# A change to a kernel

A Trainium2 kernel in raw Bass. Each change is traced through the code before it is run; then its result is given, and at the end why.

## The inputs

From the reference program:

~~~python
kernel_name = 'mk_vit_tower_d1_tok_img256_r4_ecae91'
~~~

The reference program's inputs, by name, type and shape:

~~~text
x: float32 [32, 64, 64, 1]
L0_tok_p_w: float32 [3, 32]
L0_tok_p_b: float32 [32]
L0_tok_fw1: float32 [4, 32, 32, 12, 12, 2]
L0_tok_fw2: float32 [4, 32, 32, 12, 12, 2]
L0_tok_w_w: float32 [4, 32, 32]
L0_tok_w_b: float32 [4, 32]
L0_tok_bn_g: float32 [4, 32]
L0_tok_bn_b: float32 [4, 32]
L0_tok_q_w: float32 [32, 1]
L0_tok_q_b: float32 [1]
L0_attn_W_qkv: float32 [192, 64]
L0_attn_b_qkv: float32 [192]
L0_attn_kln_w: float32 [16, 1, 4]
L0_attn_kln_b: float32 [16, 1, 4]
L0_attn_vln_w: float32 [16, 1, 4]
L0_attn_vln_b: float32 [16, 1, 4]
L0_attn_W_proj: float32 [64, 64]
L0_attn_b_proj: float32 [64]
L0_ffn_Wr: float32 [64, 64]
L0_ffn_br: float32 [64]
L0_ffn_W1: float32 [64, 64, 128]
L0_ffn_b1: float32 [64, 128]
L0_ffn_W2: float32 [64, 128, 64]
L0_ffn_b2: float32 [64, 64]
~~~

## The kernel

This version passes the check below. Parts that the changes do not touch are left out, as marked.

~~~python
import concourse.bass as bass
from concourse import mybir
from contextlib import ExitStack
import numpy as np
B, S, CH, LAYERS = 32, 64, 32, 4
QG, JN = 4, 8
KX, KY = 24, 12
KG = KX // QG
GM = KG * KY * 2
NPIX = S * S
CW = 512
NC = NPIX // CW
YF = KY * 2
XB = 4
EPS = 1e-5
# ... lines 16 to 21 stand in the diff
    y, ky = np.arange(S, dtype=f), np.arange(KY, dtype=f)
    kx = np.array(list(range(12)) + list(range(52, 64)), dtype=f)
    cy, sy = np.cos(two_pi * np.outer(y, ky)), np.sin(two_pi * np.outer(y, ky))
# ... lines 25 to 28 left out
    fyw = np.zeros((QG, 32, 2, 2, 16), f)
# ... lines 30 to 33 left out
    txs = np.zeros((QG, 32, 2, 2, S), f)
# ... lines 35 to 37 left out
    tyx = np.zeros((2, 2, 2, 4, QG, 2, S), f)
# ... lines 39 to 65 left out
    out = dict(tri=tri, pid=pid, fxs=fxs.reshape(128, 128), fyw=fyw.reshape(128, 64), txs=txs.reshape(128, 256), tyx=tyx.reshape(128, 128),
               ident=np.eye(128), avg=avg, grid=grid, mask=mask, iota=iota,
               f1=f1.reshape(128, 96), f2=f2.reshape(128, 24), gs=gs.reshape(12, GM), tyl=tyl.reshape(128, 128), txl=txl.reshape(128, 256))
    return {k: np.ascontiguousarray(v.astype(np.float32)) for k, v in out.items()}
def vit_tower(nc, x, lift_w, fw, w_w, scales, q_w, q_b, W_qkv, b_qkv, kln_w, kln_b, vln_w, vln_b,
# ... lines 71 to 77 left out
    with ctx:
        def sb(name, shape, dt=fp32):
            return ctx.enter_context(nc.sbuf_tensor(name, shape, dt))
        def sem(name):
            return ctx.enter_context(nc.semaphore(name))
        big = sb("big", [128, JN, NPIX])
        pool_ = sb("pool", [128, 18432])
        modes, work = pool_[:, 0:9216], pool_[:, 9216:18432]
        spec = pool_[:, 3072:9216].rearrange("p (k x b) -> p k x b", k=6, x=32)
        wslot = [pool_[:, n:n + 1536] for n in (0, 1536, 9216, 10752)]
        vt = pool_[:, 9216:15360].rearrange("p (s n) -> p s n", s=3)
        dx = pool_[:, 15360:17408].rearrange("p (q c f) -> p q c f", q=QG, c=16)
        ysp = pool_[:, 12288:18432].rearrange("p (k r c b) -> p k r c b", k=3, r=2, c=CH)
        zt = pool_[:, 3072:11264].rearrange("p (s x n) -> p s x n", s=2, x=32)
        stats = pool_[:, 11264:11648].rearrange("p (n s) -> p n s", s=6)
        pix = pool_[:, 0:2048].rearrange("p (s n) -> p s n", s=2)
# ... lines 94 to 101 left out
        wlate = [pool_[:, n:n + 1536] for n in (9216, 10752, 12288, 13824)]
        wlast = [pool_[:, 0:1536], pool_[:, 1536:3072]] + wlate
        vlow = [pool_[:, n:n + 1024] for n in (15360, 16384, 1536, 10752, 12288, 13824)]
# ... lines 105 to 110 stand in the diff
        flat = big[:, :, :].rearrange("p j n -> p (j n)")
        pos = [0]
        def tail(n, rows=128):
            pos[0] += n
            return flat[0:rows, pos[0] - n:pos[0]]
        TT = 16
# ... lines 117 to 123 left out
        mx, ixf, gate = tail(128), tail(128), tail(64)
        acc = tail(1024)
        first, second, chosen = tail(1024), tail(1024), tail(512).bitcast(bf16)
        before = tail(17 * 64)
        pos_ = xc[:, 0:1024]
        ntile, base = tail(64), tail(64)
# ... lines 130 to 136 stand in the diff
        ysel = [gl, lg]
        assert pos[0] <= JN * NPIX
        wpos = [0]
        def tailw(n, rows):
            wpos[0] += n
            return modes[0:rows, wpos[0] - n:wpos[0]]
# ... lines 143 to 145 left out
        w2_all = [pool_[:, 9216 + n * 64:9280 + n * 64] for n in range(EXPERTS)]
        w1_all = [pool_[:, 13312 + n * 128:13440 + n * 128] for n in range(EXPERTS // 2)]
        w2_all += [modes[:, 1024 + n * 65:1088 + n * 65] for n in range(SLOT_TILES - EXPERTS)]
        w1_all += [modes[:, 3104 + n * 128:3232 + n * 128] for n in range((SLOT_TILES - EXPERTS) // 2)]
        w12 = modes[:, 1024:3104].rearrange("p (n c) -> p n c", c=65)
        b1_first = modes[:, 5152:5216]
        b1_all = [b1_first[:, n:n + 1] for n in range(EXPERTS)] + [w12[:, n, 64:65] for n in range(SLOT_TILES - EXPERTS)]
        qscaled = sb("qscaled", [128, 32])
        shift = pool_[:, 12032:12160]
# ... lines 155 to 158 left out
        slot = sb("slot", [128, 32], mybir.dt.uint32)
# ... lines 160 to 162 left out
        ident, avg = sb("ident", [128, 128]), sb("avg", [128, 128])
        liftt = sb("liftt", [128, 32])
        params = sb("params", [128, LAYERS, PCOLS])
        cur = sb("cur", [128, PCOLS])
        spare = params[:, 0:3, :].rearrange("p l n -> p (l n)")
# ... lines 168 to 174 stand in the diff
        qcol = sb("qcol", [128, 32])
        qb2 = sb("qb", [128, 2])
        qb, qbias = qb2[:, 0:1], qb2[:, 1:2]
        banks = ctx.enter_context(nc.psum_tensor("banks", [128, 4096], fp32))
        pairs = [banks[:, n * 1024:(n + 1) * 1024] for n in range(4)]
        PA, PB, PC, PD = [[p[:, 0:512], p[:, 512:1024]] for p in pairs]
# ... lines 181 to 194 left out
        marks_set = sem("marks_set")
        wl_in = [sem(f"wl_in{n}") for n in range(4)]
        g_done, gs_ready, t1_full, t1_taken, ex_full = (sem("g_done"), sem("gs_ready"), sem("t1_full"), sem("t1_taken"),
# ... lines 198 to 204 stand in the diff
        stat_done = sem("stat_done")
        bn_chain, bn_mm, bn_sq, bn_done = sem("bn_chain"), sem("bn_mm"), sem("bn_sq"), sem("bn_done")
        pool_past, dve_past, pe_past = sem("pool_past"), sem("dve_past"), sem("pe_past")
        out_sent, q_prep = sem("out_sent"), sem("q_prep")
# ... lines 209 to 211 left out
        var_ready, std_ready, sq_ready = sem("var_ready"), sem("std_ready"), sem("sq_ready")
        kv_full, q_full, qt_ready, kv_taken, kv_ready = (sem("kv_full"), sem("q_full"), sem("qt_ready"),
                                                         sem("kv_taken"), sem("kv_ready"))
        kvm_full, kvm_ready, att_full, rt_ready = sem("kvm_full"), sem("kvm_ready"), sem("att_full"), sem("rt_ready")
        proj_full, gelu_ready, lg_full = sem("proj_full"), sem("gelu_ready"), sem("lg_full")
        dif_ready, exp_ready, comb_ready = sem("dif_ready"), sem("exp_ready"), sem("comb_ready")
        ct_full, ct_ready, bias_full = sem("ct_full"), sem("ct_ready"), sem("bias_full")
        slots_zeroed, chosen_ready, tot_full = sem("slots_zeroed"), sem("chosen_ready"), sem("tot_full")
        texf_ready, texr_full, texp_ready, slot_ready = (sem("texf_ready"), sem("texr_full"), sem("texp_ready"),
# ... lines 221 to 231 stand in the diff
        CL = CI + CF
        M_XY, M_Z = 1024, 0
        STEPS = 6
        GROUPS = SLOT_TILES // 4
        NFIRST = 16 * (4 + QG)
        NCONST = 16 * (5 * QG + 5 + 1)
        XJ = 16 * QG
        block = ctx.enter_context(nc.Block())
        @block.sync
        def _(sp):
# ... lines 242 to 250 left out
            sp.dma_start(ident[:, :], c_ident).then_inc(first_in, 16)
# ... lines 252 to 287 left out
            for dst, src in ((fxs, c_fxs), (fyw, c_fyw), (txs, c_txs), (tyx, c_tyx), (avg, c_avg)):
                sp.dma_start(dst[:, :], src).then_inc(consts_in, 16)
# ... lines 290 to 317 left out
            sp.dma_start(wlt, w_last).then_inc(low_in, 16)
            sp.dma_start(tyl, c_tyl).then_inc(low_in, 16)
            sp.wait_ge(v_full, 5)
            sp.dma_start(txl, c_txl).then_inc(low_in, 16)
            sp.wait_ge(bn_done, LAYERS)
            for dst, src in ((wqkv[0:64, :], W_qkv), (wqkv[64:65, :], b_qkv.rearrange("(a n) -> a n", a=1)),
# ... lines 324 to 326 left out
                sp.dma_start(dst, src).then_inc(tail_in, 16)
            for n, src in enumerate((kln_w, vln_w, kln_b, vln_b)):
                sp.dma_start(lnwb[:, n * 64:(n + 1) * 64],
                             src.rearrange("h (a o) d -> a (h o d)", a=1).broadcast_to([128, 64])).then_inc(tail_in, 16)
            pv = pixels_out.rearrange("(q j) (h r n) -> r q j h n", q=QG, h=2, r=4)
            for j in range(JN):
                sp.wait_ge(b_free, B0 + LAYERS * BL - BF + j * 2 + 4)
                for r in range(4):
                    sp.dma_start(pv[r][:, j], proj[r * 32:r * 32 + QG, j, :, :]).then_inc(pixels_sent[j // 4], 16)
            for h in range(2):
                sp.wait_ge(pixels_sent[h], 256)
                for q in range(QG):
                    sp.dma_start(res[q * 32:(q + 1) * 32, h * 512:(h + 1) * 512].rearrange("p (j n) -> p j n", j=4),
                                 pixels_out[q * JN + h * 4:q * JN + h * 4 + 4].rearrange("j (xp n) -> xp j n", xp=32)).then_inc(res_in, 16)
            sp.wait_ge(low_full, 1)
            for n in range(4):
                sp.dma_start(pool_[:, 9216 + n * 2048:11264 + n * 2048], w_first[:, n * 2048:(n + 1) * 2048]).then_inc(first_sent, 16)
# ... lines 344 to 368 stand in the diff
            marks += [(g * 32, g * 32 + 32, 14, 1.0 - 2.0 * (g % 2)) for g in range(QG)]
            for n, (r0, r1, c, value) in enumerate(marks):
# ... lines 371 to 378 left out
            nz = SLOT_TILES * 64 // 2
            pool.memset(big[:, 0, 0:nz], 0.0).then_inc(zeroed, 1)
            pool.wait_ge(zeroed, 5)
            for h in range(2):
                pool.dma_start(slots_x[h * SLOT_TILES * 64:(h + 1) * SLOT_TILES * 64, :].rearrange("(p r) n -> p (r n)", p=128),
# ... lines 384 to 387 left out
            for n, (dst, value) in enumerate(fills):
# ... lines 389 to 392 left out
            for k in range(2):
                pool.wait_ge(slot_ready, k + 1)
                for t in range(TT):
                    pool.indirect_dma_start(slots_x, bass.IndirectOffsetOnAxis(ap=slot[:, k * TT + t:k * TT + t + 1], axis=0),
                                            xn[:, t * 64:(t + 1) * 64], None).then_inc(scattered, 16)
            for g in range(GROUPS):
                pool.wait_ge(yg_ready, g + 1)
                pool.dma_start(slots_y[g * 512:(g + 1) * 512, :].rearrange("(k p) n -> p k n", k=4),
# ... lines 401 to 411 stand in the diff
            act.wait_ge(consts_in, NCONST)
            def forward(l):
# ... lines 414 to 421 left out
            def inverse(l):
                def u_out(p, c, a):
                    full, free, P = ((c_full, c_free, PC), (d_full, d_free, PD))[a]
# ... lines 425 to 453 left out
            def mixed_out(k):
                y = vlow[k].rearrange("p (b n) -> p b n", n=32)
                for v in range(2):
                    o = (k % 3) * 1024 + v * 512
                    act.wait_ge(v_taken, 2 * k + v + 1)
                    act.activation(y[:, :, v * 12:v * 12 + 12], banks[:, o:o + 384].rearrange("p (x b) -> p b x", b=B),
                                   ACT.Copy).then_inc(v_copied, 1)
# ... lines 461 to 480 left out
            def xt_out(n):
                for b in range(4):
                    act.wait_ge(xt_full, n * 4 + b + 1)
                    act.activation(xt[0:64, b * 512:(b + 1) * 512], (PB + PC)[b][0:64, :], ACT.Copy).then_inc(xt_ready, 1)
            deviation(1, 1.0, TT)
            xt_out(0)
            for b in range(4):
                act.wait_ge(kv_taken, b + 1)
                act.activation(sq[:, b * 512:(b + 1) * 512], xc[:, b * 512:(b + 1) * 512], ACT.Square).then_inc(sq_ready, 1)
            for b in range(4):
                act.wait_ge(q_full, b + 1)
                act.activation(qt[:, b * 512:(b + 1) * 512], (PC + PD)[b][0:64, :], ACT.Copy).then_inc(qt_ready, 1)
            deviation(2, 1.0 / 3, 512)
            act.preload_act_table(ACT.Gelu)
            for b in range(2):
                act.wait_ge(proj_full, b + 1)
                act.activation(gl[:, b * 512:(b + 1) * 512], PA[b][:, :], ACT.Gelu).then_inc(gelu_ready, 1)
# ... lines 498 to 501 left out
            act.activation(gate[:, 16:32], gate[:, 0:16], ACT.Exp).then_inc(exp_ready, 1)
            def turned(g):
                act.wait_ge(xg_turned, g + 1)
                if g > 1:
                    act.wait_ge(hid_full, g - 1)
                act.activation(xgt[:, g % 2, :], PA[g % 2][:, 0:256], ACT.Copy).then_inc(xgt_ready, 1)
# ... lines 508 to 519 left out
            for g in range(GROUPS):
                if g + 2 < GROUPS:
                    turned(g + 2)
                if g + 1 < GROUPS:
                    if (g + 1) * 4 >= EXPERTS:
                        act.wait_ge(wd_in[g + 1 - EXPERTS // 4], 128)
                    units(g + 1)
        @block.vector
        def _(dve):
            for s, n in ((a_free, 2), (b_free, 2), (c_free, 2), (d_free, 2), (v_free, 4)):
                dve.sem_inc(s, n)
            def forward(l):
# ... lines 532 to 540 left out
                def rows_out(j):
# ... lines 542 to 552 left out
                    dve.sem_inc(dx_ready, 1)
                def spectra_out(j):
# ... lines 555 to 557 left out
                    src = P[:, :].rearrange("p (h n) -> p h n", h=2)[:, :, 0:384].rearrange("p h (m c) -> p m h c", c=16)
                    dst = spec.rearrange("p k x (j q) -> p j q k x", q=QG)[:, j]
                    dve.transpose(dst, src).then_inc(free, 1)
# ... lines 561 to 567 left out
            def mixing(l):
                dve.tensor_copy(cur[:, :], params[:, l, :]).then_inc(cur_ready, 1)
                for n, base in ((1, 1024), (0, 2560), (2, 0)):
                    dve.wait_ge(m_full, 2 * l + 1 + n // 2)
                    P = banks[:, base:base + 1536]
                    src = bass.AP(P.tensor, P.offset, [P.ap[0], [1, 64], [512, 2], [64, 16]])
                    dve.transpose(ysp[:, n].rearrange("p r c b -> p (r c) b"), src).then_inc(m_free, 1)
            def inverse(l):
                def turn(p, h):
# ... lines 577 to 580 left out
                    P = banks[:, 0:2048]
                    src = P.rearrange("p (g k n) -> p n k g", g=QG, k=8)
                    dst = zt[:, p % 2].rearrange("p x (q c) -> p c q x", q=QG)[:, h * 16:(h + 1) * 16]
                    dve.transpose(dst, src).then_inc(z_free, 1)
                def take(p, c, a):
                    dve.wait_ge((c_free, d_free)[a], C0 + l * CL + p * NC + c + 3)
                    src = big[:, 2 * p + a, :].rearrange("p (h k n) -> p k h n", h=2, k=NC)[:, c]
                    dve.bn_stats(stats[:, (2 * p + a) * NC + c, :], src).then_inc(stat_done, 1)
# ... lines 589 to 596 left out
            def norm(l):
                n = [0]
                def step(ins):
                    n[0] += 1
                    ins.then_inc(bn_chain, 1)
                    dve.wait_ge(bn_chain, l * 8 + n[0])
                dve.wait_ge(stat_done, (l + 1) * JN * NC)
                dve.sem_inc(dve_past, 1)
# ... lines 605 to 611 left out
                dve.tensor_scalar(bn[:, 4:5], PD[0][:, 1:2], EPS, None, ALU.add).then_inc(bn_sq, 1)
# ... lines 613 to 618 left out
                dve.sem_inc(bn_done, 1)
            dve.wait_ge(first_in, NFIRST)
            dve.tensor_tensor(lsel.rearrange("p (m c) -> p m c", m=24), liftr.unsqueeze(1).to_broadcast([24, 24, CH]),
                              ident[0:24, 0:24].unsqueeze(2).to_broadcast([24, 24, CH]), ALU.mult).then_inc(lsel_ready, 1)
# ... lines 623 to 628 left out
            dve.tensor_copy(gsum, PD[0][:, 0:GM]).then_inc(d_free, 1)
            for h in range(2):
                dve.wait_ge(c_full, h + 1)
                dve.tensor_copy(xsp[:, h * 384:(h + 1) * 384], PC[h][0:24, 0:384]).then_inc(c_free, 1)
            dve.wait_ge(d_free, 3)
            for k in range(6):
                full, free, P = ((a_full, a_free, pairs[0]), (b_full, b_free, pairs[1]))[k % 2]
                dve.wait_ge(full, 2 + k // 2 + 1)
                src = P[:, :].rearrange("p (h n) -> p h n", h=2)[:, :, 0:384].rearrange("p h (x b) -> p h x b", b=B)
                g = gsum[:, k * KX:(k + 1) * KX].rearrange("p (h x) -> p h x", h=2).unsqueeze(3).to_broadcast([128, 2, 12, B])
                dve.tensor_tensor(spec[:, k, 0:KX, :].rearrange("p (h x) b -> p h x b", h=2), src, g, ALU.add).then_inc(free, 1)
            dve.wait_ge(d_full, 2)
            dve.tensor_copy(lmix, PD[1][:, 0:128]).then_inc(d_free, 1)
            dve.wait_ge(d_free, 4)
            dve.sem_inc(lmix_ready, 1)
# ... lines 644 to 647 left out
            for l in range(1, LAYERS - 1):
# ... lines 649 to 651 left out
                if l == LAYERS - 2:
# ... lines 653 to 655 left out
                    dve.memset(spare[:, 368:389], 0.0).then_inc(col_zero, 1)
# ... lines 657 to 666 left out
            for g in range(QG):
                r = slice(g * 32, (g + 1) * 32)
                dve.tensor_copy(gram[r, :], PD[1][r, (g % 2) * 32:(g % 2 + 1) * 32]).then_inc(gs_ready, 1)
            dve.tensor_scalar(qg, qcol[:, :], cur[:, 129:130], None, ALU.mult)
            def plain_out(k):
                for v in range(2):
# ... lines 673 to 677 left out
                    dve.bn_stats(sx[:, 2 * k + v, :], banks[:, o:o + 384]).then_inc(x_taken, 1)
            def sum_out(k):
                dve.wait_ge(v_full, k + 1)
                for v in range(2):
                    o = (k % 3) * 1024 + v * 512
                    if k == 0 and v == 0:
                        dve.tensor_reduce(col[0][0:32], banks[0:32, 0:32], mybir.AxisListType.X, ALU.add).then_inc(mean_ready, 1)
                    dve.bn_stats(sv[:, 2 * k + v, :], banks[:, o:o + 384]).then_inc(v_taken, 1)
            y0 = pool_[0:64, 0:768].rearrange("p (x b) -> p x b", b=B)
            def line_sums():
                dve.wait_ge(v_copied, 2)
# ... lines 689 to 703 left out
            dve.tensor_tensor(gw.rearrange("p (g o) -> p g o", g=QG), PD[1][0:32, 64:192].rearrange("p (g o) -> p g o", g=QG),
                              cur[0:32, 0:32].unsqueeze(1).to_broadcast([32, QG, 32]), ALU.mult).then_inc(t1_taken, 1)
# ... lines 706 to 727 left out
            then(dve.tensor_tensor(col[8], col[8], PD[1][:, 192:193], ALU.add))
# ... lines 729 to 734 left out
            dve.scalar_tensor_tensor(bn[:, 4:5], PD[0][:, 401:402], K, bn[:, 3:4], ALU.mult, ALU.add).then_inc(bn_sq, 1)
            dve.wait_ge(bn_sq, 2 * LAYERS)
            then(dve.reciprocal(bn[:, 6:7], bn[:, 5:6]))
            dve.tensor_scalar(qs, qg, bn[:, 6:7], None, ALU.mult).then_inc(q_prep, 1)
            then(dve.tensor_tensor(bn[:, 8:9], bn[:, 6:7], cur[:, 129:130], ALU.mult))
            then(dve.tensor_tensor(bn[:, 2:3], bn[:, 2:3], cur[:, 128:129], ALU.add))
            then(dve.tensor_tensor(bn[:, 7:8], bn[:, 2:3], bn[:, 8:9], ALU.mult))
# ... lines 742 to 756 stand in the diff
                            banks[:, 2048:4096].rearrange("p (q n) -> p q n", q=QG)[:, :, 0:256]).then_inc(tl_ready, 1)
            n = [0]
            def step(ins):
                n[0] += 1
                ins.then_inc(tail_chain, 1)
                dve.wait_ge(tail_chain, n[0])
            def spread(a, k):
                return a.unsqueeze(2).to_broadcast([a.shape[0], a.shape[1], k])
            def grouped(a, k):
                return a.rearrange("p (g k) -> p g k", k=k)
            def over_deviation(dst, groups, k):
                step(dve.reciprocal(red3[:, 0:groups], red3[:, 0:groups]))
                step(dve.tensor_tensor(grouped(dst, k), grouped(xc[:, 0:groups * k], k), spread(red3[:, 0:groups], k),
                                       ALU.mult))
            def normalise(src, dst, turn):
                c, w = grouped(xc[:, 0:1024], 64), grouped(sq[:, 0:1024], 64)
                step(dve.tensor_reduce(red[:, 0:TT], grouped(src, 64), mybir.AxisListType.X, ALU.add))
                step(dve.tensor_scalar(red[:, 0:TT], red[:, 0:TT], 1.0 / 64, None, ALU.mult))
# ... lines 775 to 778 left out
                dve.sem_inc(var_ready, 1)
# ... lines 780 to 793 left out
            dve.sem_inc(xn_ready, 1)
            for b in range(4):
                dve.wait_ge(kv_full, b + 1)
                dve.tensor_copy(xc[:, b * 512:(b + 1) * 512], (PA + PB)[b][:, :]).then_inc(kv_taken, 1)
            for b in range(4):
                dve.wait_ge(sq_ready, b + 1)
                step(dve.tensor_reduce(red2[:, b * 128:(b + 1) * 128], grouped(sq[:, b * 512:(b + 1) * 512], 4),
                                       mybir.AxisListType.X, ALU.add))
            dve.sem_inc(var_ready, 1)
# ... lines 803 to 805 left out
            for h in range(2):
                s_, r = slice(h * 1024, (h + 1) * 1024), red3[:, h * 256:(h + 1) * 256]
# ... lines 808 to 813 left out
                dve.sem_inc(kv_ready, 1)
            for q in range(QG):
                dve.wait_ge(kvm_full, q + 1)
                step(dve.tensor_tensor(grouped(kvm[:, q * 512:(q + 1) * 512], 64), grouped((PA + PB)[q][0:64, :], 64),
                                       mask.unsqueeze(1).to_broadcast([64, JN, 64]), ALU.mult))
            dve.sem_inc(kvm_ready, 1)
# ... lines 820 to 824 left out
            dve.wait_ge(gelu_ready, 2)
            step(dve.tensor_tensor(res, res, gl, ALU.add))
            normalise(res, xn, 3)
            dve.sem_inc(xn_ready, 1)
# ... lines 829 to 844 left out
            dve.sem_inc(chosen_ready, 1)
            step(dve.tensor_tensor(gate[:, 0:16], m8[:, :, 1], m8[:, :, 0], ALU.subtract))
            dve.sem_inc(dif_ready, 1)
# ... lines 848 to 866 left out
            dve.sem_inc(texf_ready, 1)
# ... lines 868 to 875 left out
            for n_, hot in enumerate((first, second)):
                step(dve.tensor_tensor(sq[:, 0:1024], pos_, hot, ALU.mult))
                s_ = slice(n_ * TT, (n_ + 1) * TT)
                step(dve.tensor_reduce(slotf[:, s_], grouped(sq[:, 0:1024], 64), mybir.AxisListType.X, ALU.add))
                step(dve.tensor_tensor(slotf[:, s_], slotf[:, s_], e8[:, :, n_], ALU.add))
                dve.tensor_copy(slot[:, s_], slotf[:, s_]).then_inc(slot_ready, 1)
            dve.wait_ge(texr_full, 1)
            dve.tensor_copy(texp[0:1, :], PD[0][0:1, 0:128]).then_inc(texp_ready, 1)
# ... lines 884 to 890 left out
            dve.sem_inc(comb_ready, 1)
# ... lines 892 to 899 left out
            def outputs(g):
                dve.wait_ge(yg_full, g + 1)
                if g > 3:
                    dve.wait_ge(yg_out[g % 4], g // 4 * 16)
                dve.tensor_copy(yg[:, g % 4, :], PC[g % 2][:, 0:256]).then_inc(yg_ready, 1)
            dve.wait_ge(first_sent, 80)
            units(0)
            for g in range(GROUPS):
                if g + 1 < GROUPS:
                    if (g + 1) * 4 >= EXPERTS:
                        dve.wait_ge(wd_in[g + 1 - EXPERTS // 4], 128)
                    units(g + 1)
                outputs(g)
            for b in range(4):
                dve.wait_ge(ct_full, b + 1)
                dve.tensor_copy(ct[:, b * 512:(b + 1) * 512], (PB + PC)[b][0:64, :]).then_inc(ct_ready, 1)
            for b in range(2):
# ... lines 917 to 930 stand in the diff
            for n in range(B // 2):
                P, full = ((PA, a_full), (PB, b_full))[n // 8]
# ... lines 933 to 936 left out
            pe.matmul(PD[0][:, 0:GM], liftg[:, :], gspec, start=True, stop=True).then_inc(d_full, 1)
            pe.wait_ge(a_free, 4)
            pe.wait_ge(b_free, 4)
            for h in range(2):
                for a in range(2):
                    o = a * KX * B + h * 384
                    mm = pe.matmul(PC[h][0:24, 0:384], f2[:, a, :], xk[:, o:o + 384], start=(a == 0), stop=(a == 1))
# ... lines 944 to 946 left out
            for k in range(6):
                full, free, P = ((a_full, a_free, PA), (b_full, b_free, PB))[k % 2]
# ... lines 949 to 957 left out
            def forward(l):
# ... lines 959 to 970 left out
                def rows(j):
# ... lines 972 to 974 left out
                    for h in range(2):
                        for g in range(4):
                            src = vt[:, (2 * j + g % 2) % 3, :].rearrange("p (x h c) -> p h x c", x=32, h=2)
# ... lines 978 to 985 left out
                def columns(j):
# ... lines 987 to 989 left out
                    for r in range(2):
                        for k in range(2):
                            for c in range(2):
                                m = slice(c * 64, (c + 1) * 64)
                                src = dx[m, :, :, r * 16 + k * 6:r * 16 + k * 6 + 6].rearrange("p q c f -> p q f c")
# ... lines 995 to 1036 left out
            def inverse(l, first):
                base = C0 + l * CL
                def spread(p, h):
                    pe.wait_ge(z_free, l * JN + 2 * p + h)
                    for t in range(2):
                        for r in range(2):
                            for a in range(2):
                                for g in range(QG):
                                    m, j = slice(g * 32, (g + 1) * 32), 2 * p + a
                                    o = (PA + PB)[g][a * 64:(a + 1) * 64, t * 192:(t + 1) * 192]
                                    last = pe.matmul(o, txs[m, r * 128 + t * 64:r * 128 + t * 64 + 64],
                                                     ysp[m, :, r, h * 16:(h + 1) * 16, j * 4:j * 4 + 4], start=(r == 0), stop=(r == 1))
                    last.then_inc(z_full, 1)
                def conv(p, c, a):
                    free, P = ((c_free, PC), (d_free, PD))[a]
                    pe.wait_ge(free, base + p * NC + c + 1)
                    src = big[:, 2 * p + a, :].rearrange("p (h k n) -> p k h n", h=2, k=NC)[:, c]
# ... lines 1054 to 1095 left out
            def norm(l):
                pe.wait_ge(bn_mm, l * 4 + 1)
                pe.matmul(PD[0][:, 0:1], avg[:, :], bn[:, 0:1], start=True, stop=True).then_inc(bn_mm, 1)
                pe.wait_ge(bn_mm, l * 4 + 3)
                pe.matmul(PD[0][:, 1:2], avg[:, :], bn[:, 3:4], start=True, stop=True).then_inc(bn_mm, 1)
# ... lines 1101 to 1109 left out
            def plain(k):
# ... lines 1111 to 1113 left out
                if k > 2:
                    pe.wait_ge(v_copied, 2 * k - 4)
# ... lines 1116 to 1138 left out
            pe.matmul(PD[1][0:32, 64:192], gram, cur[:, 0:128], start=True, stop=True).then_inc(t1_full, 1)
# ... lines 1140 to 1145 left out
            pe.matmul(PD[1][:, 192:193], gw, bn[0:32, 12:13], start=True, stop=True).then_inc(ex_full, 1)
            pe.wait_ge(mean_ready, 1)
            pe.matmul(PD[0][:, 400:401], avg[:, :], col[0], start=True, stop=True).then_inc(bn_mm, 2)
# ... lines 1149 to 1151 left out
            mixed(5)
            pe.wait_ge(bn_mm, 4 * LAYERS - 1)
            pe.matmul(PD[0][:, 401:402], avg[:, :], col[10], start=True, stop=True).then_inc(bn_mm, 1)
# ... lines 1155 to 1162 stand in the diff
                    if c % 4 == 0:
                        pe.wait_ge(b_free, j * 2 + b0 + c // 4 + 1)
# ... lines 1165 to 1179 stand in the diff
                    for q in range(QG):
                        m, o = slice(q * 32, (q + 1) * 32), (4 + q) * 512 + (j // 4) * 128
                        last = pe.matmul(banks[(j % 4) * 32:(j % 4) * 32 + 12, o:o + 128], xlow[m, j, r, :],
# ... lines 1183 to 1186 left out
            for h in range(2):
                for x2 in range(2):
                    for t in range(2):
                        for q in range(QG):
                            for i in range(4):
                                r, o = slice(i * 32, i * 32 + KY), i * 512 + h * 128 + x2 * 64
                                w = tlow.rearrange("p (q h t x k) -> p q h t k x", q=QG, h=2, t=2, k=2)[r, q, h, t, x2]
# ... lines 1194 to 1205 stand in the diff
            pe.wait_ge(ones_set, 2)
            pe.wait_ge(xt_ready, 4)
            for t in range(TT):
                last = pe.matmul((PA + PB)[t // 4][:, (t % 4) * 128:(t % 4 + 1) * 128], xt[:, t * 128:(t + 1) * 128],
                                 wqkv[:, 64:192], start=True, stop=True)
                if t % 4 == 3:
                    last.then_inc(kv_full, 1)
# ... lines 1213 to 1231 stand in the diff
                    o = (PC + PD)[j // 2][0:64, (j % 2) * 256:(j % 2 + 1) * 256]
                    last = pe.matmul(o.rearrange("p (x n) -> p x n", x=2)[:, :, q * 32:(q + 1) * 32],
# ... lines 1234 to 1236 left out
            for t in range(TT):
                if t % 4 == 0:
                    pe.wait_ge(rt_ready, t // 4 + 1)
                last = pe.matmul(PA[t // 8][:, (t % 8) * 64:(t % 8 + 1) * 64], rt[:, t * 128:(t + 1) * 128], wproj[:, :],
# ... lines 1241 to 1246 stand in the diff
            for t in range(TT):
                last = pe.matmul(PA[t // 8][:, (t % 8) * 64:(t % 8 + 1) * 64], xt[:, t * 128:(t + 1) * 128], wroute[:, :],
                                 start=True, stop=True)
# ... lines 1250 to 1253 left out
            for b in range(2):
                pe.matmul(PC[b][:, :], ones_m[:, :], chosen[:, b * 512:(b + 1) * 512], start=True, stop=True)
            for b in range(2):
                last = pe.matmul(PB[b][:, :], tri16[:, :], chosen[:, b * 512:(b + 1) * 512], start=True, stop=True)
            last.then_inc(tot_full, 1)
# ... lines 1259 to 1269 stand in the diff
                    pe.wait_ge(wd_in[g - EXPERTS // 4], 128)
                pe.wait_ge(xgt_ready, g + 1)
# ... lines 1272 to 1274 left out
                for k in range(4):
                    r, o = slice((k % 2) * 64, (k % 2 + 1) * 64), slice(k // 2 * 128, (k // 2 + 1) * 128)
                    last = pe.matmul((PB, PD)[g % 2][k % 2][:, o], w1_all[2 * g + k // 2][r, :], xgt[r, g % 2, o], start=True,
                                     stop=True)
                last.then_inc(hid_full, 1)
            def outputs(g):
# ... lines 1281 to 1284 left out
                for k in range(4):
                    last = pe.matmul(PC[g % 2][:, k * 64:(k + 1) * 64], hid[:, g % 2, k * 128:(k + 1) * 128], w2_all[4 * g + k],
# ... lines 1287 to 1292 stand in the diff
            for g in range(GROUPS):
                if g + 2 < GROUPS:
# ... lines 1295 to 1300 left out
            tokens_to_columns(comb, PB + PC, ct_full)
            pe.wait_ge(ct_ready, 4)
            for t in range(TT):
                last = pe.matmul(PD[t // 8][:, (t % 8) * 64:(t % 8 + 1) * 64], ct[:, t * 128:(t + 1) * 128], b2all[:, :],
# ... lines 1305 to 1373 left out
~~~

## The check

Each version is built for the chip and then run in the instruction-level simulator with its race detector on. The run must end, and the outputs must be finite and agree with the reference within bounds. A version can fail by a data race, a semaphore race, a deadlock, NaN or inf, wrong values, a read of memory that it has not written, or a refusal by the build. The simulator fills memory that was never written with NaN and refuses most reads of bytes that still belong to an earlier tile.

## Change 1, to the kernel above

~~~diff
--- before.py
+++ after.py
@@ -16,6 +16,8 @@
 EXPERTS, TOKENS = 64, B * S
 SLOT_TILES = 2 * TOKENS // 128 + EXPERTS
 PCOLS = 128 + 3
+XG = 8
+PARTS = (8, 4, 2, 2)
 def constants():
     f = np.float64
     two_pi = 2 * np.pi / S
@@ -105,6 +107,7 @@
         tyl, wlt, txl = pool_[:, 11776:11904], pool_[:, 11904:12032], pool_[:, 13312:13568]
         xlow = pool_[:, 14848:15040].rearrange("p (j r k) -> p j r k", j=JN, r=2)
         tlow = pool_[:, 17408:18432]
+        turned_p = pool_[:, 3072:4608]
         first_x = pool_[0:64, 17536:18304].rearrange("p (x b) -> p x b", b=B)
         pair = pool_[0:64, 768:1152].rearrange("p (k b) -> p k b", k=12)
         wflat = modes[:, 4608:9216]
@@ -130,7 +133,7 @@
         run = [tail(128), tail(128)]
         slotf, texf = tail(32), tail(1)
         ones_m = tail(64).bitcast(bf16)
-        xg = wflat[:, 3072:4096].rearrange("p (s n) -> p s n", s=4)
+        xg = modes[:, 5632:7680].rearrange("p (s n) -> p s n", s=XG)
         xgt = tail(512).rearrange("p (s n) -> p s n", s=2)
         hid = tail(1024).rearrange("p (s n) -> p s n", s=2)
         yg = tail(1024).rearrange("p (s n) -> p s n", s=4)
@@ -168,7 +171,7 @@
         sx = spare[:, 0:72].rearrange("p (u s) -> p u s", s=6)
         sv = spare[:, 72:144].rearrange("p (u s) -> p u s", s=6)
         gram, gw = spare[:, 144:176], spare[0:32, 176:304]
-        minus_p = spare[:, 389:393]
+        minus_p = pool_[:, 15040:15072]
         qs, qg = spare[:, 304:336], spare[:, 336:368]
         col = [spare[:, 368 + n:369 + n] for n in range(21)]
         bn = sb("bn", [128, 16])
@@ -198,7 +201,7 @@
                                                         sem("ex_full"))
         x_full, x_taken, m_turn, v_copied = (sem("x_full"), sem("x_taken"), sem("m_turn"), sem("v_copied"))
         v_full, v_taken, col_zero, mean_ready = sem("v_full"), sem("v_taken"), sem("col_zero"), sem("mean_ready")
-        low_in, p_full, p1_full, p1_ready = sem("low_in"), sem("p_full"), sem("p1_full"), sem("p1_ready")
+        low_in, p_full, p1_full, p1_ready, p1_turned = sem("low_in"), sem("p_full"), sem("p1_full"), sem("p1_ready"), sem("p1_turned")
         tl_full, tl_ready, low_full = sem("tl_full"), sem("tl_ready"), sem("low_full")
         cur_ready = sem("cur_ready")
         qbias_ready = sem("qbias_ready")
@@ -221,11 +224,11 @@
                                                          sem("slot_ready"))
         scattered = sem("scattered")
         first_sent, wd_in = sem("first_sent"), [sem(f"wd_in{s}") for s in range((SLOT_TILES - EXPERTS) // 4)]
-        xg_in, yg_out = [sem(f"xg_in{s}") for s in range(4)], [sem(f"yg_out{s}") for s in range(4)]
+        xg_in, yg_out = [sem(f"xg_in{s}") for s in range(XG)], [sem(f"yg_out{s}") for s in range(4)]
         xg_turned, xgt_ready, hid_full, hid_ready = sem("xg_turned"), sem("xgt_ready"), sem("hid_full"), sem("hid_ready")
         odd_ready = sem("odd_ready")
         yg_full, yg_ready = sem("yg_full"), sem("yg_ready")
-        gathered, sum_ready = [sem("gathered0"), sem("gathered1")], sem("sum_ready")
+        gathered, sum_ready = [sem(f"gathered{s}") for s in range(len(PARTS))], sem("sum_ready")
         A0, B0, C0, D0 = 5, 5, 2, 2
         AL, BL, BF = JN, JN, JN
         CI, CF = 32, JN // 2
@@ -344,25 +347,32 @@
             sp.dma_start(b1_first, w_first[:, 8192:8256]).then_inc(first_sent, 16)
             def tokens(g):
                 src = slots_x[g * 512:(g + 1) * 512, :].rearrange("(k p) n -> p k n", k=4)
-                sp.dma_start(xg[:, g % 4, :].rearrange("p (k n) -> p k n", k=4), src).then_inc(xg_in[g % 4], 16)
+                sp.dma_start(xg[:, g % XG, :].rearrange("p (k n) -> p k n", k=4), src).then_inc(xg_in[g % XG], 16)
             sp.wait_ge(texp_ready, 1)
             es = nc.values_load_multi_w_load_instructions(texp[0:1, 0:SLOT_TILES - EXPERTS],
                                                           engines=(mybir.EngineType.SP,), min_val=0,
                                                           max_val=EXPERTS - 1)[1]
-            for n in range(SLOT_TILES - EXPERTS):
+            def further(n):
                 r, e = slice((n % 2) * 64, (n % 2 + 1) * 64), bass.ds(es[n], 1)
                 sp.dma_start(w12[:, n, :], w_two[e, :, :].rearrange("e p n -> (e p) n")).then_inc(wd_in[n // 4], 16)
                 sp.dma_start(w1_all[EXPERTS // 2 + n // 2][r, :], w_one[e, :, :].rearrange("e p n -> (e p) n")).then_inc(wd_in[n // 4], 16)
+            for n in range(16):
+                further(n)
             sp.wait_ge(scattered, 32 * 16)
             for g in range(GROUPS):
-                if g > 3:
-                    sp.wait_ge(xg_turned, g - 3)
+                if g >= XG:
+                    sp.wait_ge(xg_turned, g - XG + 1)
                 tokens(g)
-            sp.wait_ge(sum_ready, 2)
-            for q in range(QG):
-                sp.dma_start(out[q * JN:(q + 1) * JN].rearrange("j (xp x) y -> xp j (x y)", x=2),
-                             acc[q * 32:(q + 1) * 32, :].rearrange("p (j n) -> p j n", j=JN)).then_inc(out_sent, 16)
-            sp.wait_ge(out_sent, 64)
+                if 4 <= g < 20:
+                    further(g + 12)
+            t = 0
+            for part, count in enumerate(PARTS):
+                sp.wait_ge(sum_ready, part + 1)
+                for q in range(QG):
+                    sp.dma_start(out[q * JN + t // 2:q * JN + (t + count) // 2].rearrange("j (xp x) y -> xp j (x y)", x=2),
+                                 acc[q * 32:(q + 1) * 32, t * 64:(t + count) * 64].rearrange("p (j n) -> p j n", n=128)).then_inc(out_sent, 16)
+                t += count
+            sp.wait_ge(out_sent, 64 * len(PARTS))
         @block.gpsimd
         def _(pool):
             marks = [(0, 64, 13, 0.0), (64, 128, 13, 1.0), (0, 128, 12, 1.0)]
@@ -401,11 +411,14 @@
                                yg[:, g % 4, :].rearrange("p (k n) -> p k n", k=4)).then_inc(yg_out[g % 4], 16)
             for s in range(4):
                 pool.wait_ge(yg_out[s], GROUPS // 4 * 16)
-            for t in range(TT):
-                for k in range(2):
-                    pool.indirect_dma_start(ysel[k][:, t * 64:(t + 1) * 64], None, slots_y,
-                                            bass.IndirectOffsetOnAxis(ap=slot[:, k * TT + t:k * TT + t + 1],
-                                                                      axis=0)).then_inc(gathered[t // 8], 16)
+            t = 0
+            for part, count in enumerate(PARTS):
+                for _ in range(count):
+                    for k in range(2):
+                        pool.indirect_dma_start(ysel[k][:, t * 64:(t + 1) * 64], None, slots_y,
+                                                bass.IndirectOffsetOnAxis(ap=slot[:, k * TT + t:k * TT + t + 1],
+                                                                          axis=0)).then_inc(gathered[part], 16)
+                    t += 1
         @block.scalar
         def _(act):
             act.wait_ge(marks_set, 7)
@@ -742,15 +755,18 @@
             then(dve.tensor_tensor(bn[:, 9:10], cur[:, 130:131], bn[:, 7:8], ALU.subtract))
             then(dve.scalar_tensor_tensor(bn[:, 9:10], cur[:, 128:129], bn[:, 8:9], bn[:, 9:10], ALU.mult, ALU.add))
             dve.wait_ge(p_full, 1)
+            dve.tensor_scalar(minus_p, PD[1][:, 208:240], -1.0, None, ALU.mult).then_inc(q_prep, 1)
             dve.tensor_copy(qscaled[:, :], PD[1][:, 208:240]).then_inc(q_prep, 1)
             dve.tensor_copy(shift, bn[:, 9:10].to_broadcast([128, 128])).then_inc(q_prep, 1)
             dve.sem_inc(bn_done, 1)
-            dve.tensor_scalar(minus_p, PD[1][:, 208:212], -1.0, None, ALU.mult).then_inc(q_prep, 1)
             dve.wait_ge(q_prep, 5)
             dve.tensor_scalar(qbias[:, :], PD[0][:, 402:403], qb[:, 0:1], None, ALU.add).then_inc(qbias_ready, 1)
             dve.wait_ge(p1_full, 1)
+            dve.transpose(turned_p[:, 0:1024], pairs[0]).then_inc(p1_turned, 1)
+            dve.transpose(turned_p[:, 1024:1536], PC[0]).then_inc(p1_turned, 1)
+            dve.wait_ge(p1_turned, 2)
             for r in range(2):
-                src = banks[:, 0:192].rearrange("p (j k h r) -> p r j h k", j=JN, k=6, h=2)[:, r]
+                src = turned_p.rearrange("p (k j m) -> p j m k", k=6, m=32)[:, :, r:r + 3:2]
                 dve.tensor_copy(xlow[:, :, r, :].rearrange("p j (h k) -> p j h k", h=2), src).then_inc(p1_ready, 1)
             dve.wait_ge(tl_full, 1)
             dve.tensor_copy(tlow.rearrange("p (q n) -> p q n", q=QG),
@@ -917,14 +933,16 @@
                 dve.wait_ge(bias_full, b + 1)
                 s_ = slice(b * 512, (b + 1) * 512)
                 step(dve.tensor_tensor(acc[:, s_], PD[b][:, :], res[:, s_], ALU.add))
-            for b in range(2):
-                s_ = slice(b * 512, (b + 1) * 512)
-                dve.wait_ge(gathered[b], 16 * 16)
+            t = 0
+            for part, count in enumerate(PARTS):
+                s_, t0 = slice(t * 64, (t + count) * 64), t
+                dve.wait_ge(gathered[part], count * 32)
                 for k, g0 in ((0, 48), (1, 32)):
                     y = grouped(ysel[k][:, s_], 64)
-                    step(dve.tensor_tensor(y, y, spread(gate[:, g0 + b * 8:g0 + b * 8 + 8], 64), ALU.mult))
+                    step(dve.tensor_tensor(y, y, spread(gate[:, g0 + t0:g0 + t0 + count], 64), ALU.mult))
                     step(dve.tensor_tensor(acc[:, s_], acc[:, s_], ysel[k][:, s_], ALU.add))
                 dve.sem_inc(sum_ready, 1)
+                t += count
         @block.tensor
         def _(pe):
             pe.wait_ge(images_in, 5 * 16)
@@ -1155,8 +1173,21 @@
             pe.wait_ge(low_in, 48)
             pe.wait_ge(q_prep, 1)
             pe.matmul(PD[1][:, 208:240], wlt, qs, start=True, stop=True).then_inc(p_full, 1)
-            pe.wait_ge(q_prep, 3)
             b0 = B0 + LAYERS * BL - BF
+            pe.wait_ge(v_copied, 12)
+            def low_part(k, q):
+                o = (0, 512, 2048)[k // 2] + (k % 2) * 256
+                return banks[q * 32:(q + 1) * 32, o:o + 256].rearrange("p (j n) -> p j n", j=JN)
+            for k in range(6):
+                for q in range(QG):
+                    v = vlow[k].rearrange("p (j q n) -> p q j n", j=JN, q=QG)[:, q]
+                    pe.matmul(low_part(k, q), qs, v, start=(k % 2 == 0), stop=False)
+            pe.wait_ge(q_prep, 4)
+            for k in range(6):
+                for q in range(QG):
+                    s_ = spec[:, k].rearrange("p x (j q) -> p q j x", q=QG)[:, q]
+                    last = pe.matmul(low_part(k, q), minus_p, s_, start=False, stop=(k % 2 == 1))
+            last.then_inc(p1_full, 1)
             pe.matmul(PD[0][:, 402:403], shift, qcol[:, 0:1], start=True, stop=True).then_inc(q_prep, 1)
             for j in range(JN):
                 for c in range(NC):
@@ -1165,15 +1196,6 @@
                     r = (c % 4) * 32
                     pe.matmul(PB[c // 4][r:r + 32, :], qscaled[:, :], big[:, j, c * CW:(c + 1) * CW], start=True,
                               stop=True).then_inc(v_free, 1)
-            pe.wait_ge(v_copied, 12)
-            pe.wait_ge(q_prep, 5)
-            for k in range(6):
-                for j in range(JN):
-                    o = banks[:, j * 24 + k * 4:j * 24 + k * 4 + 4]
-                    pe.matmul(o, vlow[k][:, j * 128:(j + 1) * 128], qs[:, 0:4], start=True, stop=False)
-                    for q in range(QG):
-                        last = pe.matmul(o[q * 32:(q + 1) * 32], spec[:, k, :, j * 4 + q], minus_p, start=False, stop=True)
-            last.then_inc(p1_full, 1)
             pe.wait_ge(p1_ready, 2)
             for j in range(JN):
                 for r in range(2):
@@ -1194,12 +1216,17 @@
                                 last = pe.matmul(banks[q * 32:(q + 1) * 32, o:o + 64], w, tyl[r, t * 64:(t + 1) * 64],
                                                  start=(t == 0), stop=(t == 1))
             last.then_inc(low_full, 1)
+            marks_bf = ident[:, :].bitcast(bf16)
+            def keep_busy(n, bank):
+                for _ in range(n):
+                    pe.matmul(bank[:, 256:512], marks_bf[:, 0:128], marks_bf[:, 0:256], start=True, stop=True)
             def tokens_to_columns(src, banks_, full):
                 for t in range(TT):
                     last = pe.transpose(banks_[t // 4][0:64, (t % 4) * 128:(t % 4 + 1) * 128], src[:, t * 64:(t + 1) * 64],
                                         ident[:, :])
                     if t % 4 == 3:
                         last.then_inc(full, 1)
+            keep_busy(48, PD[1])
             pe.wait_ge(xn_ready, 1)
             tokens_to_columns(xn, PB + PC, xt_full)
             pe.wait_ge(tail_in, 15 * 16)
@@ -1213,19 +1240,24 @@
             for b in range(4):
                 pe.matmul((PC + PD)[b][0:64, :], wqkv[:, 0:64], xt[:, b * 512:(b + 1) * 512], start=True,
                           stop=True).then_inc(q_full, 1)
+            pe.wait_ge(kv_taken, 1)
+            keep_busy(24, PA[0])
+            pe.wait_ge(sq_ready, 4)
+            keep_busy(40, PA[0])
+            pe.wait_ge(kv_taken, 4)
             for h in range(2):
                 pe.wait_ge(kv_ready, h + 1)
-                for q in range(QG):
-                    r = slice(q * 32, (q + 1) * 32)
-                    for j in range(h * 4, h * 4 + 4):
-                        for x2 in range(2):
-                            o = (j * 2 + x2) * 128
+                for j in range(h * 4, h * 4 + 4):
+                    for x2 in range(2):
+                        for q in range(QG):
+                            r, o = slice(q * 32, (q + 1) * 32), (j * 2 + x2) * 128
                             last = pe.matmul((PA + PB)[q][0:64, j * 64:(j + 1) * 64], kv[r, o:o + 64],
                                              kv[r, o + 64:o + 128], start=(x2 == 0), stop=(x2 == 1))
-                    if h == 1:
-                        last.then_inc(kvm_full, 1)
+                            if j == JN - 1 and x2 == 1:
+                                last.then_inc(kvm_full, 1)
+            pe.wait_ge(qt_ready, 4)
+            keep_busy(16, PD[1])
             pe.wait_ge(kvm_ready, 1)
-            pe.wait_ge(qt_ready, 4)
             for j in range(JN):
                 for q in range(QG):
                     qv = qt[:, j * 256:(j + 1) * 256].rearrange("p (x n) -> p x n", x=2)[:, :, q * 32:(q + 1) * 32]
@@ -1241,6 +1273,8 @@
                                  start=True, stop=True)
                 if t % 8 == 7:
                     last.then_inc(proj_full, 1)
+            pe.wait_ge(gelu_ready, 2)
+            keep_busy(60, PD[1])
             pe.wait_ge(xn_ready, 2)
             tokens_to_columns(xn, PB + PC, xt_full)
             pe.wait_ge(xt_ready, 8)
@@ -1259,11 +1293,12 @@
             pe.wait_ge(texf_ready, 1)
             pe.matmul(PD[0][0:1, 0:128], texf[:, 0:1], ident[:, :], start=True, stop=True).then_inc(texr_full, 1)
             def turn(g):
-                pe.wait_ge(xg_in[g % 4], g // 4 * 16 + 16)
                 if g > 1:
                     pe.wait_ge(xgt_ready, g - 1)
+                    keep_busy(4, PA[g % 2])
+                pe.wait_ge(xg_in[g % XG], g // XG * 16 + 16)
                 for k in range(2):
-                    last = pe.transpose(PA[g % 2][:, k * 128:(k + 1) * 128], xg[:, g % 4, k * 128:(k + 1) * 128], ident[:, :])
+                    last = pe.transpose(PA[g % 2][:, k * 128:(k + 1) * 128], xg[:, g % XG, k * 128:(k + 1) * 128], ident[:, :])
                 last.then_inc(xg_turned, 1)
             def hidden(g):
                 if g * 4 >= EXPERTS:
@@ -1287,6 +1322,8 @@
                                      start=True, stop=True)
                 last.then_inc(yg_full, 1)
             pe.wait_ge(first_sent, 80)
+            pe.wait_ge(scattered, 30 * 16)
+            keep_busy(48, PA[0])
             turn(0)
             turn(1)
             hidden(0)
~~~

### Trace

1. Hunks in order.
 - Constants: `XG = 8` and `PARTS = (8, 4, 2, 2)`.
 - `turned_p` is pool_ 3072:4608. `xg` moves to modes 5632:7680 with eight slots. `minus_p` moves to pool_ 15040:15072 with 32 columns.
 - Semaphores: new `p1_turned`, eight `xg_in`, four `gathered`.
 - SP: `further(n)` is split 16 early and 16 inside the group loop, with four output parts. Pool: gathers by part.
 - DVE: `minus_p` is written earlier, two transposes precede `xlow`, and the final sums go by part.
 - PE: the low part moves before the projections, with swapped operands, in banks 0, 1 and 4. `keep_busy` is added in many places, the kvm loops are reordered, and there is a new wait on `scattered`.

2. `q_prep` counts. DVE increments for qs (1), minus_p (2), qscaled (3) and shift (4); PE's `PD[0][:, 402:403]` matmul gives 5. PE waits 1, then `pe.wait_ge(q_prep, 4)`, then issues the fifth. DVE waits 5 before qbias. Every value has one possible history, so this closes.

3. Low part, PSUM bits. k=0 writes bank 0 columns 0:256, start=True, for q=0..3. k=1 writes columns 256:512, start=False. The Trainium skill's PSUM page says `first_mm` clears the whole bank on the quadrants written, so k=1 finds clear bits and overwrites. k=2,3 do the same in bank 1 and k=4,5 in bank 4. The second loop is start=False everywhere and adds. The even k never get stop=True, but that page says last_mm changes nothing. The sums are right.

4. Are those banks free? `mixed_out(3)` reads banks 0,1 and `mixed_out(5)` banks 4,5; ACT waits `v_taken` before each copy, so `pe.wait_ge(v_copied, 12)` covers both readers. Could the earlier wait deadlock? `mixed_out(5)` needs mixed(5), already issued on PE, and `sum_out(5)`, which precedes qs. ACT's order around it is in omitted lines.

5. Shapes. v is [128, 8, 32] with image j*4+q, and s_ is [128, 8, 32] with the same split. The output is [32, 8, 32]. Block transposes put entry (m, k, j, n) at partition q*32+n, column k*256+j*32+m. `[:, :, r:r+3:2]` picks m = r and r+2, i.e. h*2+r, giving [128, 8, 2, 6], equal to the destination. Old column order was (h r), so the values agree.

6. `turned_p` overlays spec k=0 and half of k=1. DVE waits `p1_full`, which comes from the last matmul that reads spec. The copies wait `p1_turned` 2. Later matmuls into banks 4..7 wait `p1_ready` 2. This closes.

7. `minus_p` lies inside wlate[3] (13824:15360), just above xlow. The last weight read is in mixed(5), before the p_full matmul on PE; PE matmuls complete in program order and DVE waits `p_full`. vlow[5] ends at 14848. w_first overwrites the place only after `low_full`. No overlap in time.

8. `xg` at 5632:7680: b1_first ends at 5216 and w1 at 5152. The printed lines show no other user of `wflat`. Slot use: g=8 waits `xg_turned` 1, and g=23 waits 16. PE waits `g // XG * 16 + 16` on each slot's own semaphore. Each slot's previous DMA was consumed before the next is issued, so no mixing.

9. `further`: n=16..19 are issued at g=4..7 and group 20 needs wd_in[4]=128. n=31 comes at g=19 behind `xg_turned` 12, and group 23 needs wd_in[7]. There is no cycle.

10. keep_busy operands: ident bitcast to bf16 is [128, 256] and holds 0 and 1.0, so the output is finite [128, 256] in one bank.
 - First call, PD[1]: `tl_ready` belongs to the read of that bank, and the low_full matmuls need tlow; its wait is omitted.
 - PA[0] after `kv_taken` 1: the DVE copy of that bank is finished. PD[1] after `qt_ready` 4: ACT finished it. PD[1] after `gelu_ready` 2: the rt_ready waits precede it.
 - In `turn(g)`, `xgt_ready` g-1 precedes the write to PA[g%2], whose reader was turned(g-2). For g=2 that is 1, turned(0). All these close.

11. kvm reorder: for fixed j, x2=0 then x2=1 in bank q, with only other banks between. start=True clears bits of finished columns only. Row tiles 32q write different banks. `kvm_full` rises four times, in q order.

12. Output parts: counts sum to 16. Part 1 has t=8, count=4: out rows q*8+4 : q*8+6, acc columns 512:768, two j of 128. Gather waits are count*32: 256, 128, 64, 64, each the full total of its own semaphore. SP waits 256 on out_sent, the full total. Gate slices stay in 32:64.

13. `pe.wait_ge(scattered, 30 * 16)`. Who increments? Pool issues 32 indirect DMAs, each +16 on the one semaphore, with nothing waiting between them within a batch of 16. The total is 512 and the wait asks for 480. The DMA page says two DMAs in flight on one semaphore can fill each other's count, that an intermediate value does not name which landed, and that the same queue gives no completion order. Pool waits for none of the 32 scatters before it issues the next, so different sets of increments can meet this wait.

14. Does a later line make it definite? Nothing before `keep_busy(48, PA[0])` does; SP's own wait is the full 32 * 16. No data rests on PE's wait, since turn(0) waits xg_in[0]. So values do not suffer, only the semaphore rule. The other DMA waits examined above use full totals or a semaphore per slot, and `gathered` gets one semaphore per part on this same Pool queue, which suggests that partial counts are not accepted there.

15. Weighing: values, banks and buffers close. The only place left open is the partial count on `scattered`, reached before the experts run. If the detector treats the Pool queue's increments as ordered, the version passes; by the stated DMA ordering it is a wait that different increments can meet. The forecast is a semaphore race there, with real doubt.

Verdict before the run: it fails with a semaphore race (chance of passing: 45 in 100).

### Result

The version failed with a semaphore race.

~~~text
SemaphoreRace: PE (I-9524) waits for semaphore $206 scattered >= 480, which can be met by Pool (I-1018) (incremented it to 16), Pool (I-1021) (incremented it to 32), Pool (I-1024) (incremented it to 48), Pool (I-1027) (incremented it to 64), Pool (I-1030) (incremented it to 80), Pool (I-1033) (incremented it to 96), Pool (I-1036) (incremented it to 112), Pool (I-1039) (incremented it to 128), Pool (I-1042) (incremented it to 144), Pool (I-1045) (incremented it to 160), Pool (I-1048) (incremented it to 176), Pool (I-1051) (incremented it to 192), Pool (I-1054) (incremented it to 208), Pool (I-1057) (incremented it to 224), Pool (I-1060) (incremented it to 240), Pool (I-1063) (incremented it to 256), Pool (I-1067) (incremented it to 272), Pool (I-1070) (incremented it to 288), Pool (I-1073) (incremented it to 304), Pool (I-1076) (incremented it to 320), Pool (I-1079) (incremented it to 336
~~~

## Trying a fix

Step 13 found it: `pe.wait_ge(scattered, 30 * 16)` is the message's PE wait for 480 on $206. The listed Pool increments rise by 16 towards 512; the printed text is cut at 336. The wait must ask for all 32 scatters, as SP's already does.

~~~diff
--- before.py
+++ after.py
@@ -1323,5 +1323,5 @@
                 last.then_inc(yg_full, 1)
             pe.wait_ge(first_sent, 80)
-            pe.wait_ge(scattered, 30 * 16)
+            pe.wait_ge(scattered, 32 * 16)
             keep_busy(48, PA[0])
             turn(0)
~~~

Pool issues exactly 32 scatters of 16 each, so 512 is met only when every one has landed, and no increment remains uncounted. SP already waits for the same total before it loads tokens, so PE gains no circular dependency. `gathered`, `first_sent` and `out_sent` are waited at full totals. The risk left is a second fault hidden behind this one, in the added `keep_busy` writes or the moved buffers, whose neighbours are partly omitted. Chance of passing: 86 in 100.

The patched version passed the check.

The run confirms that the full total closes the race and that no fault lay hidden behind it in this check; the patched version was not run on a chip. The patch cures the fault by making the wait definite. It gives up starting `keep_busy(48, PA[0])` before all the scatters have landed. The other hunks passed together and none was tested alone. Since no data rests on this wait, deleting it would also remove the race; that was not run.

## Why change 1 failed

For a wait for at least a count, an increment left uncounted is safe when it is ordered after the wait or after the increments counted; here the last two are ordered after neither. The Trainium skill's DMA page says that DMAs in flight on one semaphore can fill each other's count. Before the change no printed line has PE wait on this semaphore, and SP asked for the full total.

On a chip the early or late wait would only move the warm-up matmuls: `turn(0)` waits `xg_in[0]`, whose load follows SP's full wait. Only the checker objects; a chip run is not shown.

The trace in hindsight. The forecast was right. Step 13 decided it, and step 14 showed that no data rests on the wait. Step 6 says too much: the matmul into `PD[0][:, 402:403]`, bank 6, follows `p1_full` and does not wait `p1_ready`; the transposes read only banks 0, 1 and 4, so its conclusion stands. The result settles the doubt of step 15 whether the detector treats the Pool queue's increments as ordered: for these it does not. Steps 4 and 10 leaned on left-out lines (ACT's order around `mixed_out(5)`, the wait before the `low_full` matmuls). The patched version keeps those parts as they were and passed.

To carry over. When a change adds a wait for part of a DMA semaphore's total, check that every increment the count leaves out is ordered after the wait or after the increments it counts; a wait meant only for timing is still judged this way.
